# A change to a kernel

A Trainium2 kernel in Tile. Each change is traced through the code before it is run; then its result is given, and at the end why.

## The inputs

From the reference program:

~~~python
kernel_name = 'mk_recurrent_d2_jaxref_r8_8e7c6c'
~~~

The reference program's inputs, by name, type and shape:

~~~text
L0_attn_x: float32 [1, 2048, 128]
L0_attn_Wq: float32 [128, 128]
L0_attn_bq: float32 [128]
L0_attn_Wk: float32 [128, 128]
L0_attn_bk: float32 [128]
L0_attn_Wv: float32 [128, 128]
L0_attn_bv: float32 [128]
L0_ffn_Wqkv: float32 [384, 128]
L0_ffn_bqkv: float32 [384]
L0_ffn_Wo: float32 [128, 128]
L0_ffn_bo: float32 [128]
L0_ffn_g1: float32 [128]
L0_ffn_be1: float32 [128]
L0_ffn_g2: float32 [128]
L0_ffn_be2: float32 [128]
L0_ffn_Wg: float32 [8, 128]
L0_ffn_W1: float32 [8, 128, 512]
L0_ffn_b1: float32 [8, 512]
L0_ffn_W2: float32 [8, 512, 128]
L0_ffn_b2: float32 [8, 128]
L1_attn_W_qkv: float32 [128, 384]
L1_attn_W_out: float32 [128, 128]
L1_ffn_g1: float32 [128]
L1_ffn_g2: float32 [128]
L1_ffn_Wq: float32 [128, 128]
L1_ffn_Wkc: float32 [32, 128]
L1_ffn_Wvc: float32 [32, 128]
L1_ffn_Wo: float32 [128, 128]
L1_ffn_Wr: float32 [8, 128]
L1_ffn_expert_bias: float32 [8]
L1_ffn_sW1: float32 [128, 128]
L1_ffn_sW2: float32 [128, 128]
L1_ffn_sW3: float32 [128, 128]
L1_ffn_eW1: float32 [8, 128, 128]
L1_ffn_eW2: float32 [8, 128, 128]
L1_ffn_eW3: float32 [8, 128, 128]
~~~

## The kernel

This version passes the check below. Parts that the changes do not touch are left out, as marked.

~~~python
import math
from contextlib import ExitStack
import numpy as np
import concourse.bass as bass
import concourse.tile as tile
from concourse import mybir
from concourse.masks import make_identity
from concourse._compat import with_exitstack
F32 = mybir.dt.float32
F32R = mybir.dt.float32r
I32 = mybir.dt.int32
U8 = mybir.dt.uint8
AF = mybir.ActivationFunctionType
ALU = mybir.AluOpType
AX = mybir.AxisListType
PSUM = bass.MemoryType.PSUM
P = 128
T = 2048
NT = T // P
G = 4
NG = NT // G
GW = G * P
E = 8
FC = 4
H0 = 4
DK = P // H0
H1 = 16
HD = P // H1
CS = 64
NC = T // CS
GC = GW // CS
KR = 3 * DK + 2
NS = NT + E - 1
# ... lines 34 to 45 left out
ROWS = [("bo", P), ("g1", P), ("be1", P), ("g2", P), ("be2", P), ("bv", P)]
@with_exitstack
def two_layers(ctx: ExitStack, tc: tile.TileContext, a: dict, out: bass.AP):
    nc = tc.nc
    consts = ctx.enter_context(tc.tile_pool(name="consts", bufs=1))
    weights = ctx.enter_context(tc.tile_pool(name="weights", bufs=1))
# ... lines 52 to 66 stand in the diff
        eng.dma_start(t, a[name])
        lo = 0
        out = {}
        for part, w in parts:
            out[part] = t[:, lo : lo + w]
            lo += w
        return out
# ... lines 74 to 80 stand in the diff
        rows[name] = rows_t[:, lo : lo + w]
        lo += w
    load_x(2)
    wa0 = pack("attn0", nc.scalar, l0)
    load_x(3)
    ident = consts.tile([P, P], F32, tag="ident", name="ident")
    make_identity(nc, ident)
    causal = consts.tile([P, P], F32, tag="causal", name="causal")
    nc.gpsimd.memset(causal, 0.0)
    nc.gpsimd.affine_select(
        out=causal, in_=causal, compare_op=ALU.is_ge, fill=NEG, base=0,
        pattern=[[-1, P]], channel_multiplier=1,
# ... lines 93 to 95 left out
    nc.gpsimd.affine_select(
        out=before_t, in_=before_t, compare_op=ALU.is_gt, fill=0.0, base=0,
        pattern=[[1, P]], channel_multiplier=-1,
# ... lines 99 to 106 left out
    nc.gpsimd.iota(part_i, pattern=[[0, 1]], base=0, channel_multiplier=1)
# ... lines 108 to 110 left out
    nc.gpsimd.iota(first_i, pattern=[[P, NS]], base=0, channel_multiplier=0)
# ... lines 112 to 124 left out
    def rsqrt(ve, name):
# ... lines 126 to 129 left out
        nc.vector.tensor_scalar(
            r.bitcast(I32), ve.bitcast(I32), -0.5, float(0x5F3759DF), ALU.mult, ALU.add
        )
        nc.vector.tensor_scalar(vh, ve, -0.5, None, ALU.mult)
        for _ in range(3):
            nc.vector.tensor_tensor(t, r, r, ALU.mult)
            nc.vector.tensor_tensor(t, t, vh, ALU.mult)
            nc.vector.scalar_tensor_tensor(r, t, 1.5, r, ALU.add, ALU.mult)
# ... lines 138 to 157 stand in the diff
    def spread(row, shape=(P, G, P)):
        return row.unsqueeze(1).to_broadcast(list(shape))
    def first_of_largest(v, pool, name, nt=NT):
        mx = pool.tile([P, nt], F32, tag=f"fl_mx{nt}", name=f"flm_{name}", bufs=2)
        oh = pool.tile([P, nt, E], F32, tag=f"fl_oh{nt}", name=f"flo_{name}", bufs=2)
        cm = pool.tile([P, nt], F32, tag=f"fl_cm{nt}", name=f"flc_{name}", bufs=2)
        whole = [P, nt, E]
        nc.vector.tensor_reduce(mx, v, AX.X, ALU.max)
        nc.vector.tensor_tensor(oh, v, mx.unsqueeze(2).to_broadcast(whole), ALU.is_equal)
        nc.vector.tensor_tensor(oh, oh, rev.unsqueeze(1).to_broadcast(whole), ALU.mult)
        nc.vector.tensor_reduce(cm, oh, AX.X, ALU.max)
        nc.vector.tensor_tensor(oh, oh, cm.unsqueeze(2).to_broadcast(whole), ALU.is_equal)
        return mx, oh
    def gate_stream(z, s, g, th):
        sl = slice(g * G, (g + 1) * G)
        nc.scalar.activation(th, z[:, sl, :], AF.Tanh, scale=0.5)
        nc.vector.scalar_tensor_tensor(th, th, 1.0, z[:, sl, :], ALU.add, ALU.mult)
        nc.vector.scalar_tensor_tensor(th, th, 0.5, s[:, sl, :], ALU.mult, ALU.mult)
# ... lines 176 to 211 stand in the diff
            nc.tensor.matmul(
                ps[:, j, :], lhsT=xnT[:, n * P : (n + 1) * P], rhs=wf, start=False, stop=True
            )
        r, mr = factors(ps, range(G), 1e-5, f"y0_{g}")
        for j in range(G):
            nc.scalar.activation(
                y[:, g * G + j, :P], ps[:, j, :], AF.Identity,
                bias=mr[:, j : j + 1], scale=r[:, j : j + 1],
            )
    def f_lg(g):
        cols = slice(g * GW, (g + 1) * GW)
# ... lines 223 to 229 stand in the diff
                ps[:, j * E : (j + 1) * E], lhsT=yT[:, n * P : (n + 1) * P], rhs=wg0["wgT"],
                start=True, stop=True,
            )
        nc.vector.tensor_copy(
            lg[:, g * G : (g + 1) * G, :], ps[:, : G * E].rearrange("p (j e) -> p j e", j=G)
# ... lines 235 to 247 stand in the diff
                ps[:, j, :], lhsT=xnT[:, n * P : (n + 1) * P], rhs=wa0["wvT"],
# ... lines 249 to 271 stand in the diff
    cum = l0.tile([P, E * NT + 1], F32, tag="cum", name="cum")
    nc.gpsimd.memset(cum[:, 0:1], 0.0)
    nc.vector.tensor_tensor_scan(
        cum[:, 1:], ones_t, count[:, :P], 0.0, ALU.mult, ALU.add
    )
    lo_e = cum[:, 0 : E * NT].rearrange("p (e n) -> p e n", e=E)[:, :, 0]
    hi_e = cum[:, 1:].rearrange("p (e n) -> p e n", e=E)[:, :, NT - 1]
    room = small.tile([P, E], F32, tag="room", name="room")
# ... lines 280 to 288 left out
    whole = [P, NT, E]
# ... lines 290 to 317 left out
    owned = small.tile([P, NS], F32, tag="owned", name="owned")
    nc.vector.tensor_reduce(owned, owner, AX.X, ALU.add)
    nc.vector.tensor_scalar(owned, owned, float(E - 1), float(P), ALU.min, ALU.mult)
    wrow = l0.tile([P, NS], I32, tag="wrow", name="wrow")
    nc.vector.tensor_scalar(wrow, owned, part_f, None, ALU.add)
    def causal_scores(n):
        width = (n + 1) * P
# ... lines 325 to 334 stand in the diff
                nc.vector.tensor_tensor(d, d, causal, ALU.add)
            nc.vector.tensor_reduce(
                mx[:, i : i + 1], s[:, : hi - lo], AX.X, ALU.max, negate=len(parts) == 1
            )
            held.append((lo, hi, s))
        neg = mx[:, 0:1]
        if len(parts) > 1:
            neg = small.tile([P, 1], F32, tag="neg", name=f"neg{n}")
            nc.vector.tensor_reduce(neg, mx[:, : len(parts)], AX.X, ALU.max, negate=True)
        for lo, hi, s in held:
            nc.scalar.activation(pr[:, lo:hi], s[:, : hi - lo], AF.Exp, bias=neg)
# ... lines 346 to 360 stand in the diff
        turned = turn(0)
        for i, ks in enumerate(blocks):
            pt = turned
            if i + 1 < len(blocks):
                turned = turn(i + 1)
            yield
            for j, k in enumerate(ks):
                nc.tensor.matmul(
                    po[:, : P + 1], lhsT=pt[:, j * P : (j + 1) * P], rhs=val[:, k, :],
                    start=k == 0, stop=k == nk - 1,
                )
        rec = small.tile([P, 1], F32, tag="rec", name=f"rec{n}")
        nc.vector.reciprocal(rec, po[:, P : P + 1])
        nc.vector.scalar_tensor_tensor(
            s0[:, n, :], po[:, :P], rec, rows["bv"], ALU.mult, ALU.add
        )
# ... lines 377 to 390 stand in the diff
                break
    wts, xts, ids, hts = {}, {}, {}, {}
    def expert_weights(t):
        w = l0.tile([P, WROW], F32, tag="wt", name=f"wt{t}", bufs=WAHEAD + 1)
# ... lines 395 to 399 left out
    def expert_rows(t):
        k = min(G, NS - t)
        xr = l0.tile([P, G, P + 1], F32, tag="xr", name=f"xr{t}", bufs=3)
        nc.sync.dma_start(
            xr[:, :k, :],
            sorted_in[t * P : (t + k) * P, :].rearrange("(n p) d -> p n d", p=P),
# ... lines 406 to 412 stand in the diff
        nc.vector.tensor_scalar(
            xt[:, : k * P], tp[:, : k * P], wg0["g1"], wg0["be1"], ALU.mult, ALU.add
        )
        for j in range(k):
            xts[t + j] = xt[:, j * P : (j + 1) * P]
# ... lines 418 to 424 stand in the diff
                ps[:, f * P : (f + 1) * P], lhsT=w[:, f * P : (f + 1) * P], rhs=xts[t],
                start=True, stop=True,
# ... lines 427 to 433 left out
                    ht[:, f, :], ps[:, f * P : (f + 1) * P], bias, 0.0, ALU.add, ALU.max
                )
# ... lines 436 to 442 stand in the diff
                start=f == 0, stop=f == FC - 1,
            )
        o = l0.tile([P, P], F32, tag="eo", name=f"eos{t}", bufs=4)
        nc.vector.tensor_tensor(o, ps[:, :P], w[:, 2 * FC * P + FC :], ALU.add)
        apart(
            nc.gpsimd.indirect_dma_start(
                out=moe_d[:, :], out_offset=bass.IndirectOffsetOnAxis(ap=ids.pop(t), axis=0),
# ... lines 450 to 453 left out
    ca = causal_rows()
# ... lines 455 to 458 left out
    for t in range(NS + 1):
        if t < NS:
            if t % G == 0:
                expert_turn(t, *rowsx)
                if t + G < NS:
                    rowsx = expert_rows(t + G)
            if t + WAHEAD < NS:
                expert_weights(t + WAHEAD)
            expert_first(t)
        if t >= 1:
# ... lines 469 to 476 stand in the diff
        nc.vector.tensor_tensor(y2[:, sl, :], y2[:, sl, :], spread(rows["be1"]), ALU.add)
    for g in range(NG):
        nc.sync.dma_start(
            moe[:, g * G : (g + 1) * G, :],
            moe_d[g * GW : (g + 1) * GW, :].rearrange("(n p) d -> p n d", p=P),
        )
    def z_group(g):
        sl = slice(g * G, (g + 1) * G)
        nc.gpsimd.tensor_tensor(moe[:, sl, :], moe[:, sl, :], y2[:, sl, :], ALU.add)
        tiles = list(range(g * G, (g + 1) * G))
        r, mr = factors(moe, tiles, 1e-5, f"z0_{g}")
        for i, n in enumerate(tiles):
            scale_shift(moe[:, n, :], moe[:, n, :], r[:, i : i + 1], mr[:, i : i + 1])
        yield
# ... lines 491 to 521 stand in the diff
            nc.tensor.transpose(tp[:, j * P : (j + 1) * P], src[:, j, :], ident)
        if scale is not None:
            nc.vector.tensor_scalar(dst, tp, scale, None, ALU.mult)
        else:
            evac(i, dst, tp)
    def onto_tokens(ps, lhs, w, width):
        for j in range(G):
            nc.tensor.matmul(
                ps[:, j * width : (j + 1) * width], lhsT=lhs[:, j * P : (j + 1) * P], rhs=w,
                start=True, stop=True,
# ... lines 532 to 569 stand in the diff
        mr = small.tile([P, 2, G], F32, tag="mr8", name=f"mr_x1_{g}")
        nc.vector.scalar_tensor_tensor(
            mr, mv[:, :, 0].unsqueeze(1).to_broadcast([P, 2, G]), -1.0,
            r.rearrange("p (i j) -> p i j", i=2), ALU.mult, ALU.mult,
        )
        nx = row(f"nx_{g}").rearrange("p (j d) -> p j d", j=G)
        for j in range(G):
            nc.gpsimd.tensor_scalar(
                nx[:, j, :], xs[:, g * G + j, :], r[:, G + j : G + j + 1], mr[:, 1, j : j + 1],
                ALU.mult, ALU.add,
            )
        for j in range(G):
            nc.gpsimd.tensor_scalar(
# ... lines 583 to 603 stand in the diff
        (hmask, [[-HD, H1]], 1, HD),
        (sel1, [[1, GW]], -CS, CS),
    ):
        nc.gpsimd.memset(m, 1.0)
        nc.gpsimd.affine_select(
            out=m, in_=m, compare_op=ALU.is_ge, fill=0.0, base=0,
            pattern=pattern, channel_multiplier=cm,
        )
        nc.gpsimd.affine_select(
            out=m, in_=m, compare_op=ALU.is_ge, fill=0.0, base=w - 1,
            pattern=[[-pattern[0][0], pattern[0][1]]], channel_multiplier=-cm,
        )
    late_f = a1.tile([P, CS], F32, tag="late_f", name="late_f")
    late = a1.tile([P, CS], U8, tag="late", name="late")
    nc.gpsimd.memset(late_f, 1.0)
    for c in range(2):
        v = late_f[c * CS : (c + 1) * CS, :]
        nc.gpsimd.affine_select(
            out=v, in_=v, compare_op=ALU.is_gt, fill=0.0, base=0,
            pattern=[[1, CS]], channel_multiplier=-1,
        )
    nc.vector.tensor_copy(late, late_f)
    masked = a1.tile([P, 1], F32, tag="masked", name="masked")
    nc.gpsimd.memset(masked, -65000.0)
    vbs = []
    for b in range(2):
        vb = a1.tile([P, GC, H1 // 2, 2, HD + 1], F32, tag=f"vb{b}", name=f"vb{b}")
        nc.gpsimd.memset(vb, 0.0)
        for i in range(2):
            nc.gpsimd.memset(vb[i * CS : (i + 1) * CS, :, :, i, HD : HD + 1], 1.0)
        vbs.append(vb)
    cumk = a1.tile([P, NC + 1], F32, tag="cumk", name="cumk")
    cumv = a1.tile([P, NC + 1], F32, tag="cumv", name="cumv")
    nc.vector.memset(cumk[:, 0:1], 0.0)
    nc.vector.memset(cumv[:, 0:1], 0.0)
# ... lines 639 to 644 stand in the diff
        nc.tensor.matmul(ps, lhsT=wqkv1[:, 0:P], rhs=xnT[g], start=True, stop=True)
        nc.scalar.mul(qT, ps, HD**-0.5)
        yield
        ps = bank(f"k1_{g}")
        nc.tensor.matmul(ps, lhsT=wqkv1[:, P : 2 * P], rhs=xnT[g], start=True, stop=True)
        nc.scalar.copy(kT, ps)
        xsum = small.tile([P, GC], F32, tag="xsum", name=f"xsum{g}", bufs=2)
        nc.vector.tensor_reduce(xsum, xnT[g].rearrange("p (c k) -> p c k", k=CS), AX.X, ALU.add)
        yield
        ps = bank(f"m1_{g}")
# ... lines 655 to 668 left out
        ck = a1.tile([P, GC, H1], F32, tag="ckm", name=f"ckm{g}", bufs=2)
# ... lines 670 to 675 left out
        for b in range(2):
            ps = ps_ck.tile([P, G, H1 // 2, 2, HD], F32, tag="ck", name=f"vv_{g}_{b}")
# ... lines 678 to 684 left out
            for i in range(2):
                half = slice(i * CS, (i + 1) * CS)
                nc.scalar.copy(vb[half, b * G : (b + 1) * G, :, i, 0:HD], ps[half, :, :, i, :])
            yield
        tp = bank(f"tp_cv{g}")
        nc.tensor.transpose(tp[:GC, :P], cumv[:, c0 : c0 + GC], ident)
        cv = a1.tile([GC, P], F32, tag="cv", name=f"cv{g}", bufs=2)
        nc.vector.tensor_scalar(cv, tp[:GC, :P], 0.5, None, ALU.mult)
        yield
        return qT, kT, vb, ck, cv
    def chunk_scores(n, have):
        qT, kT = have[0], have[1]
        prs = []
        for b in range(2):
            s = ps_ck.tile(whole, F32, tag="ck", name=f"ls{n}_{b}")
            for i in range(2):
                c = (2 * n + i) % GC
                kx = a1.tile(whole, F32, tag="kx", name=f"kx{n}_{b}_{i}", bufs=4)
                nc.gpsimd.tensor_tensor(
                    kx, kT[:, c * CS : (c + 1) * CS].unsqueeze(1).to_broadcast(whole),
                    hmask[:, b * 8 : (b + 1) * 8].unsqueeze(2).to_broadcast(whole), ALU.mult,
                )
                nc.tensor.matmul(
                    s[i * CS : (i + 1) * CS], lhsT=qT[:, c * CS : (c + 1) * CS], rhs=kx,
                    start=True, stop=True,
                )
            nc.vector.copy_predicated(
                s, late.unsqueeze(1).to_broadcast(whole), masked.unsqueeze(2).to_broadcast(whole)
            )
            mx = small.tile([P, H1 // 2], F32, tag="lmx", name=f"lmx{n}_{b}")
            nc.vector.tensor_reduce(mx, s, AX.X, ALU.max, negate=True)
            pr = a1.tile(whole, F32, tag="lp", name=f"lp{n}_{b}", bufs=4)
            for h in range(H1 // 2):
                nc.scalar.activation(pr[:, h, :], s[:, h, :], AF.Exp, bias=mx[:, h : h + 1])
            prs.append(pr)
            yield
        return prs
    def chunk_close(n, prs, have):
        qT, _, vb, ck, cv = have
        pts = []
        for b in range(2):
            tp = ps_ck.tile([P, G, P], F32, tag="ck", name=f"ltp{n}_{b}")
            for j in range(G):
                nc.tensor.transpose(tp[:, j, :], prs[b][:, 2 * j : 2 * j + 2, :], ident)
            pt = a1.tile([P, G, P], F32, tag="lpt", name=f"lpt{n}_{b}", bufs=3)
# ... lines 730 to 733 left out
        po = bank(f"lo{n}")
        for i in range(2):
            c = (2 * n + i) % GC
            half = slice(i * CS, (i + 1) * CS)
# ... lines 738 to 769 left out
    def chunk_out(g):
        tiles = slice(g * G, (g + 1) * G)
# ... lines 772 to 776 left out
    def chunked():
        before = None
        for g in range(NG):
            have = yield from chunk_group(g)
            for n in range(g * G, (g + 1) * G):
                prs = yield from chunk_scores(n, have)
                if before is not None:
                    yield from chunk_close(*before)
                    if before[0] % G == G - 1:
                        yield from chunk_out(before[0] // G)
                before = (n, prs, have)
        yield from chunk_close(*before)
# ... lines 789 to 804 stand in the diff
        neg = neg.rearrange("p h j -> p (h j)")
        nc.vector.tensor_copy(nhl[:, 0, :], neg)
        nc.vector.tensor_tensor(nhl[:, 1, :], neg, nhl[:, 0, :].bitcast(F32), ALU.subtract)
        yield
        tp = bank(f"tp_n{b}")
        rows = 2 * H0 * G
        nc.tensor.transpose(
            tp[:rows, :P], nhl.rearrange("p i r -> p (i r)").bitcast(F32), ident
        )
# ... lines 814 to 820 stand in the diff
    exs, boths, accs, sums, raw, oTs = {}, {}, {}, {}, {}, {}
    def scores_of(i, h):
        b, k = steps[i]
        if h % 2 == 0:
# ... lines 825 to 831 stand in the diff
        b, k = steps[i]
        if k == 0:
            accs[b] = bank(f"av2{b}", ps_av, "av2")
        for h in range(H0):
            nc.tensor.matmul(
                accs[b][h * DK : (h + 1) * DK, :], lhsT=val[:, k, :], rhs=exs[i, h // 2][:, h % 2, :],
                start=k == 0, stop=k == NT - 1,
            )
        if k == NT - 1:
            raw[b] = row(f"oT2_{b}")
            nc.vector.tensor_copy(raw[b], accs.pop(b))
        if k % 2 == 1:
            boths[i] = []
            for h in range(2):
                both = f1.tile([P, 2, GW], F32, tag="both", name=f"both{b}_{k}_{h}", bufs=3)
                nc.gpsimd.tensor_tensor(both, exs.pop((i - 1, h)), exs.pop((i, h)), ALU.add)
                boths[i].append(both)
# ... lines 849 to 886 left out
    def route(g):
        sl = slice(g * G, (g + 1) * G)
        ps = onto_tokens(bank(f"ao2_{g}"), oTs.pop(g), f1_woT, P)
        nc.vector.tensor_tensor(xn[:, sl, :], ps, xn[:, sl, :], ALU.add)
        yield
        mv = moments(xn, list(range(g * G, (g + 1) * G)), f"r2_{g}")
        ms = small.tile([P, G], F32, tag="ms", name=f"ms_r2_{g}")
        nc.vector.tensor_tensor(ms, mv[:, :, 0], mv[:, :, 0], ALU.mult)
        nc.vector.tensor_tensor(ms, ms, mv[:, :, 1], ALU.add)
        nc.vector.tensor_scalar(ms, ms, 1e-6, None, ALU.add)
        r = rsqrt(ms, f"r2_{g}")
        nx = row(f"nx2_{g}").rearrange("p (j d) -> p j d", j=G)
        for j in range(G):
            nc.vector.tensor_scalar(
# ... lines 901 to 907 stand in the diff
        lg = small.tile([P, G, E], F32, tag="lg1", name=f"lg1s_{g}")
        nc.vector.tensor_tensor(lg, ps, spread(wl1["eb"], (P, G, E)), ALU.add)
        yield
        comb = first_two(g, lg)
        yield
        tp = bank(f"tp_c{g}")
# ... lines 914 to 982 stand in the diff
            if k == 0 and b + 1 < NG:
                pk = peaks(b + 1)
            for h in range(H0):
                scores_of(i, h)
                if h == 1 or h == 3:
                    turns(pk, 2 + (k % 4 == 0))
                    turns(ck, 1)
        if 0 <= i - 1 < len(steps):
# ... lines 991 to 999 stand in the diff
    f1 = {k[7:]: v for k, v in d.items() if k.startswith("L1_ffn_")}
    a0 = {k[8:]: v for k, v in d.items() if k.startswith("L0_attn_")}
    parts = {
        "gate0": {
            "wv": f0["Wqkv"][2 * P : 3 * P], "woT": f0["Wo"].T, "wgT": f0["Wg"].T,
            "bv": col(f0["bqkv"][2 * P : 3 * P]), "g1": col(f0["g1"]), "be1": col(f0["be1"]),
# ... lines 1006 to 1021 left out
    rows = {
# ... lines 1023 to 1062 left out
~~~

## The check

Each version is built for the chip and then run in the instruction-level simulator with its race detector on. The run must end, and the outputs must be finite and agree with the reference within bounds. A version can fail by a data race, a semaphore race, a deadlock, NaN or inf, wrong values, a read of memory that it has not written, or a refusal by the build. The simulator fills memory that was never written with NaN and refuses most reads of bytes that still belong to an earlier tile. Tile gives a tile its slot at its first write; tiles of one tag take their slots in the order in which the code first writes them, while other ready work may be reordered; a deadlock over slots is found when the kernel is built.

## Change 1, to the kernel above

~~~diff
--- before.py
+++ after.py
@@ -52,15 +52,16 @@
     keep = ctx.enter_context(tc.tile_pool(name="keep", bufs=1))
     small = ctx.enter_context(tc.tile_pool(name="small", bufs=4))
     dram = ctx.enter_context(tc.tile_pool(name="dram", bufs=1, space=bass.MemoryType.DRAM))
-    pss = ctx.enter_context(ExitStack())
-    ps_0 = pss.enter_context(tc.tile_pool(name="ps_0", bufs=8, space=PSUM))
+    ps_av = ctx.enter_context(tc.tile_pool(name="ps_av", bufs=1, space=PSUM))
+    ps_ck = ctx.enter_context(tc.tile_pool(name="ps_ck", bufs=6, space=PSUM))
     xs = keep.tile([P, NT, P], F32, tag="xs", name="xs")
     x_in = a["x"].rearrange("(n p) d -> p n d", p=P)
     def load_x(g):
         sl = slice(g * G, (g + 1) * G)
         nc.sync.dma_start(xs[:, sl, :], x_in[:, sl, :])
-    l0s = ExitStack()
-    l0 = l0s.enter_context(tc.tile_pool(name="l0", bufs=1))
+    c0s, l0s = ExitStack(), ExitStack()
+    c0 = c0s.enter_context(tc.tile_pool(name="c0", bufs=1))
+    l0 = l0s.enter_context(tc.tile_pool(name="l0", bufs=1, side="right"))
     def pack(name, eng, pool):
         parts = PACKS[name]
         t = pool.tile([P, sum(w for _, w in parts)], F32, tag=name, name=name)
@@ -74,7 +75,7 @@
     load_x(0)
     wg0 = pack("gate0", nc.scalar, l0)
     load_x(1)
-    rows_t = l0.tile([P, sum(w for _, w in ROWS)], F32, tag="rows", name="rows")
+    rows_t = c0.tile([P, sum(w for _, w in ROWS)], F32, tag="rows", name="rows")
     nc.scalar.dma_start(rows_t, a["rows"].partition_broadcast(P))
     rows, lo = {}, 0
     for name, w in ROWS:
@@ -138,20 +139,20 @@
         return r
     def factors(src, tiles, eps, name):
         mv = moments(src, tiles, name)
-        ve = small.tile([P, G], F32, tag="rs_ve", name=f"ve_{name}")
+        ve = small.tile([P, len(tiles)], F32, tag="rs_ve", name=f"ve_{name}")
         nc.vector.tensor_scalar(ve, mv[:, :, 1], eps, None, ALU.add)
         r = rsqrt(ve, name)
-        mr = small.tile([P, G], F32, tag="mr", name=f"mr_{name}", bufs=6)
+        mr = small.tile([P, len(tiles)], F32, tag="mr", name=f"mr_{name}", bufs=6)
         nc.vector.scalar_tensor_tensor(mr, mv[:, :, 0], -1.0, r, ALU.mult, ALU.mult)
         return r, mr
     def scale_shift(dst, src, r, mr):
         nc.gpsimd.tensor_scalar(dst, src, r, mr, ALU.mult, ALU.add)
-    def bank0(name):
-        return ps_0.tile([P, GW], F32, tag="b", name=name)
+    def bank(name, pool=None, tag="ck"):
+        return (pool or ps_ck).tile([P, GW], F32, tag=tag, name=name)
     def by_tile(ps):
         return ps.rearrange("p (j d) -> p j d", j=G)
     def transposed(src, g, name):
-        tp = bank0(f"tp_{name}_{g}")
+        tp = bank(f"tp_{name}_{g}")
         for j in range(G):
             nc.tensor.transpose(tp[:, j * P : (j + 1) * P], src[:, g * G + j, :P], ident)
         return tp
@@ -176,36 +177,36 @@
         nc.vector.tensor_tensor(xs[:, sl, :], xs[:, sl, :], th, ALU.add)
     wf = l0.tile([P, P], F32, tag="wf", name="wf")
     bf = l0.tile([1, P], F32, tag="bf", name="bf")
-    ps = bank0("wf_ps")
+    ps = bank("wf_ps")
     nc.tensor.matmul(ps[:, :P], lhsT=wg0["wv"], rhs=wg0["woT"], start=True, stop=True)
     nc.vector.tensor_tensor(wf, ps[:, :P], ident, ALU.add)
-    ps = bank0("bf_ps")
+    ps = bank("bf_ps")
     nc.tensor.matmul(ps[:1, :P], lhsT=wg0["bv"], rhs=wg0["woT"], start=True, stop=True)
     nc.vector.tensor_tensor(bf, ps[:1, :P], rows["bo"][:1, :], ALU.add)
     bq_s = l0.tile([P, 1], F32, tag="bq_s", name="bq_s")
     nc.vector.tensor_scalar(bq_s, wa0["bq"], 1.0 / math.sqrt(P), None, ALU.mult)
     xn = l0.tile([P, NT, P], F32, tag="xn", name="xn0")
     xnT = l0.tile([P, T], F32, tag="xnT", name="xnT0")
-    y = l0.tile([P, NT, P + 1], F32, tag="y", name="y0")
+    y = c0.tile([P, NT, P + 1], F32, tag="y", name="y0")
     yT = l0.tile([P, T], F32, tag="yT", name="yT0")
     lg = l0.tile([P, NT, E], F32, tag="lg", name="lg0")
-    qT = l0.tile([P, T], F32, tag="qT", name="qT0")
-    kT = l0.tile([P, T], F32, tag="kT", name="kT0")
-    val = l0.tile([P, NT, P + 1], F32, tag="val", name="val0")
-    s0 = l0.tile([P, NT, P], F32, tag="s0", name="s0")
+    qT = c0.tile([P, T], F32, tag="qT", name="qT0")
+    kT = c0.tile([P, T], F32, tag="kT", name="kT0")
+    val = c0.tile([P, NT, P + 1], F32, tag="val", name="val0")
+    s0 = c0.tile([P, NT, P], F32, tag="s0", name="s0")
     nc.gpsimd.memset(val[:, :, P : P + 1], 1.0)
     nc.gpsimd.iota(
         y[:, :, P : P + 1].bitcast(I32), pattern=[[P, NT]], base=0, channel_multiplier=1
     )
-    def f_x(g):
-        tiles = list(range(g * G, (g + 1) * G))
-        r, mr = factors(xs, tiles, 1e-5, f"x0_{g}")
+    def f_x(i):
+        tiles = list(range(i * NT // 2, (i + 1) * NT // 2))
+        r, mr = factors(xs, tiles, 1e-5, f"x0_{i}")
         for i, n in enumerate(tiles):
             scale_shift(xn[:, n, :], xs[:, n, :], r[:, i : i + 1], mr[:, i : i + 1])
     def f_y(g):
         cols = slice(g * GW, (g + 1) * GW)
         nc.scalar.copy(xnT[:, cols], transposed(xn, g, "xn0"))
-        ps = by_tile(bank0(f"y0_{g}"))
+        ps = by_tile(bank(f"y0_{g}"))
         for j in range(G):
             n = g * G + j
             nc.tensor.matmul(ps[:, j, :], lhsT=ones_t[:1, :], rhs=bf, start=True, stop=False)
@@ -223,7 +224,7 @@
         nc.scalar.activation(
             yT[:, cols], transposed(y, g, "y0"), AF.Identity, bias=wg0["be1"], scale=wg0["g1"]
         )
-        ps = bank0(f"lg0_{g}")
+        ps = bank(f"lg0_{g}")
         for j in range(G):
             n = g * G + j
             nc.tensor.matmul(
@@ -235,13 +236,13 @@
         )
     def f_qkv(g):
         cols = slice(g * GW, (g + 1) * GW)
-        ps = bank0(f"q0_{g}")
+        ps = bank(f"q0_{g}")
         nc.tensor.matmul(ps, lhsT=wa0["wqT"], rhs=xnT[:, cols], start=True, stop=True)
         nc.scalar.activation(qT[:, cols], ps, AF.Identity, bias=bq_s, scale=1.0 / math.sqrt(P))
-        ps = bank0(f"k0_{g}")
+        ps = bank(f"k0_{g}")
         nc.tensor.matmul(ps, lhsT=wa0["wkT"], rhs=xnT[:, cols], start=True, stop=True)
         nc.scalar.activation(kT[:, cols], ps, AF.Identity, bias=wa0["bk"])
-        ps = by_tile(bank0(f"v0_{g}"))
+        ps = by_tile(bank(f"v0_{g}"))
         for j in range(G):
             n = g * G + j
             nc.tensor.matmul(
@@ -249,23 +250,28 @@
                 start=True, stop=True,
             )
         nc.scalar.copy(val[:, g * G : (g + 1) * G, 0:P], ps)
+    f_x(0)
+    f_x(1)
     for s in range(NG + 2):
-        for lag, f in ((2, f_lg), (1, f_y), (0, f_x)):
+        for lag, f in ((2, f_lg), (0, f_y), (1, f_qkv)):
             if 0 <= s - lag < NG:
                 f(s - lag)
     sorted_in = dram.tile([SLOTS, P + 1], F32, tag="sorted_in", name="sorted_in")
     moe_d = dram.tile([T + SLOTS, P], F32, tag="moe_d", name="moe_d")
-    blank = l0.tile([P, NS, P + 1], F32, tag="blank", name="blank")
-    nc.gpsimd.memset(blank, 0.0)
-    nc.gpsimd.iota(
-        blank[:, :, P : P + 1].bitcast(I32), pattern=[[P, NS]], base=T, channel_multiplier=1
-    )
-    nc.sync.dma_start(sorted_in.rearrange("(n p) d -> p n d", p=P), blank)
+    slots = sorted_in.rearrange("(n p) d -> p n d", p=P)
+    for lo, hi in ((0, 12), (12, NS)):
+        blank = c0.tile([P, 12, P + 1], F32, tag="probs", name=f"blank{lo}", bufs=2)
+        nc.gpsimd.memset(blank, 0.0)
+        nc.gpsimd.iota(
+            blank[:, :, P : P + 1].bitcast(I32), pattern=[[P, 12]], base=T + lo * P,
+            channel_multiplier=1,
+        )
+        nc.sync.dma_start(slots[:, lo:hi, :], blank[:, : hi - lo, :])
     _, sel = first_of_largest(lg, l0, "g0")
     sel2 = sel.rearrange("p n e -> p (n e)")
-    ahead = bank0("ahead")
+    ahead = bank("ahead")
     nc.tensor.matmul(ahead[:, :P], lhsT=before_t, rhs=sel2, start=True, stop=True)
-    count = bank0("count")
+    count = bank("count")
     nc.tensor.matmul(
         count[:, :P], lhsT=ones_t, rhs=sel.rearrange("p n e -> p e n"), start=True, stop=True
     )
@@ -325,10 +331,10 @@
         q = qT[:, n * P : (n + 1) * P]
         parts = [(lo, min(lo + GW, width)) for lo in range(0, width, GW)]
         mx = small.tile([P, NG], F32, tag="mx", name=f"mx{n}")
-        pr = l0.tile([P, T], F32, tag="probs", name=f"probs{n}", bufs=2)
+        pr = c0.tile([P, T], F32, tag="probs", name=f"probs{n}", bufs=2)
         held = []
         for i, (lo, hi) in enumerate(parts):
-            s = bank0(f"s{n}_{i}")
+            s = bank(f"s{n}_{i}")
             nc.tensor.matmul(s[:, : hi - lo], lhsT=q, rhs=kT[:, lo:hi], start=True, stop=True)
             if hi == width:
                 d = s[:, hi - lo - P : hi - lo]
@@ -346,15 +352,15 @@
         return pr
     def causal_close(n, pr):
         nk = n + 1
-        po = bank0(f"av{n}")
+        po = bank(f"av{n}", ps_av, ("av2", "to2")[n % 2])
         blocks = [list(range(lo, min(lo + G, nk))) for lo in range(0, nk, G)]
         def turn(i):
-            tp = bank0(f"pt{n}_{i}")
+            tp = bank(f"pt{n}_{i}")
             for j, k in enumerate(blocks[i]):
                 nc.tensor.transpose(
                     tp[:, j * P : (j + 1) * P], pr[:, k * P : (k + 1) * P], ident
                 )
-            pt = l0.tile([P, GW], F32, tag="pt", name=f"pts{n}_{i}", bufs=3)
+            pt = c0.tile([P, GW], F32, tag="pt", name=f"pts{n}_{i}", bufs=3)
             w = len(blocks[i]) * P
             evac(i + 1, pt[:, :w], tp[:, :w])
             return pt
@@ -377,14 +383,15 @@
     def causal_rows():
         before = None
         for n in range(NT):
-            if n % G == 0:
-                f_qkv(n // G)
             pr = causal_scores(n)
             yield
             if before is not None:
                 yield from causal_close(*before)
+                closed.append(before[0])
             before = (n, pr)
         yield from causal_close(*before)
+        closed.append(before[0])
+    closed = []
     def turns(gen, n):
         for _ in range(n):
             if next(gen, "end") == "end":
@@ -406,7 +413,7 @@
         )
         return xr, k
     def expert_turn(t, xr, k):
-        tp = bank0(f"xt{t}")
+        tp = bank(f"xt{t}")
         for j in range(k):
             nc.tensor.transpose(tp[:, j * P : (j + 1) * P], xr[:, j, :P], ident)
         xt = l0.tile([P, GW], F32, tag="xt", name=f"xts{t}", bufs=2)
@@ -418,7 +425,7 @@
             ids[t + j] = xr[:, j, P : P + 1].bitcast(I32)
     def expert_first(t):
         w = wts[t]
-        ps = bank0(f"eh{t}")
+        ps = bank(f"eh{t}")
         ht = l0.tile([P, FC, P], F32, tag="ht", name=f"ht{t}", bufs=2)
         for f in range(FC):
             nc.tensor.matmul(
@@ -436,7 +443,7 @@
         hts[t] = ht
     def expert_second(t):
         w, ht = wts.pop(t), hts.pop(t)
-        ps = bank0(f"eo{t}")
+        ps = bank(f"eo{t}")
         for f in range(FC):
             nc.tensor.matmul(
                 ps[:, :P], lhsT=ht[:, f, :], rhs=w[:, (FC + f) * P : (FC + f + 1) * P],
@@ -469,8 +476,9 @@
             expert_second(t - 1)
         if t % 2 == 0:
             turns(ca, 1)
-    moe = l0.tile([P, NT, P], F32, tag="xn", name="moe")
-    y2 = l0.tile([P, NT, P], F32, tag="y2", name="y2")
+    l0s.close()
+    moe = c0.tile([P, NT, P], F32, tag="moe", name="moe")
+    y2 = c0.tile([P, NT, P], F32, tag="y2", name="y2")
     for g in range(NG):
         sl = slice(g * G, (g + 1) * G)
         nc.vector.tensor_tensor(y2[:, sl, :], y[:, sl, :P], spread(rows["g1"]), ALU.mult)
@@ -491,31 +499,24 @@
         nc.vector.tensor_tensor(moe[:, sl, :], moe[:, sl, :], spread(rows["g2"]), ALU.mult)
         nc.gpsimd.tensor_tensor(moe[:, sl, :], moe[:, sl, :], spread(rows["be2"]), ALU.add)
         yield
-        th = l0.tile([P, G, P], F32, tag="th", name=f"th0_{g}", bufs=2)
+        while len(closed) < (g + 1) * G:
+            turns(ca, 1)
+        th = c0.tile([P, G, P], F32, tag="th", name=f"th0_{g}", bufs=2)
         gate_stream(moe, s0, g, th)
         yield
-    for g in range(NG):
-        for _ in z_group(g):
-            turns(ca, 4)
-    turns(ca, 1000)
-    l0s.close()
     wl1 = pack("layer1", nc.sync, weights)
     wqkv1, wout1 = wl1["wqkv"], wl1["wout"]
     f1_wqT, f1_wkc, f1_wvcT, f1_woT = wl1["wqT"], wl1["wkcT"], wl1["wvcT"], wl1["woT"]
     f1_g1, f1_g2, f1_wrT = wl1["g1"], wl1["g2"], wl1["wrT"]
-    pss.close()
     xn = keep.tile([P, NT, P], F32, tag="xn1", name="xn1")
     s1 = keep.tile([P, NT, P], F32, tag="s1", name="s1")
     comb_d = dram.tile([NG, E, GW], F32, tag="comb_d", name="comb_d")
     parts_d = dram.tile([NG, 2, P, GW], F32, tag="parts_d", name="parts_d")
-    f1 = ctx.enter_context(tc.tile_pool(name="f1", bufs=1))
-    a1 = ctx.enter_context(tc.tile_pool(name="a1", bufs=1))
-    ps_av = ctx.enter_context(tc.tile_pool(name="ps_av", bufs=1, space=PSUM))
-    ps_ck = ctx.enter_context(tc.tile_pool(name="ps_ck", bufs=5, space=PSUM))
-    def bank(name, pool=None, tag="ck"):
-        return (pool or ps_ck).tile([P, GW], F32, tag=tag, name=name)
+    r1 = ctx.enter_context(tc.tile_pool(name="r1", bufs=1, side="right", reuse_waits="tile"))
+    a1s = ExitStack()
+    a1 = a1s.enter_context(tc.tile_pool(name="a1", bufs=1, side="right", reuse_waits="tile"))
     def row(name, dtype=F32):
-        return f1.tile([P, GW], dtype, tag="row", name=name, bufs=11)
+        return r1.tile([P, GW], dtype, tag="row", name=name, bufs=9)
     def flip(dst, src, name, scale=None, i=0):
         tp = bank(f"tp_{name}")
         for j in range(G):
@@ -532,38 +533,22 @@
             )
         return ps[:, : G * width].rearrange("p (j w) -> p j w", j=G)
     xnT, nx2T, nxT = {}, {}, {}
-    qs = f1.tile([KR, NG, H0, GW], F32R, tag="qs", name="qs")
-    ks = f1.tile([KR, T], F32R, tag="ks", name="ks")
+    qs = {0: r1.tile([KR, H0, GW], F32R, tag="qs0", name="qs0")}
+    ks = r1.tile([KR, T], F32R, tag="ks", name="ks")
     nc.gpsimd.memset(ks[3 * DK :, :].bitcast(F32), 1.0)
-    val = f1.tile([P, NT, DK], F32, tag="val", name="val2")
+    val = r1.tile([P, NT, DK], F32, tag="val", name="val2")
     ones = ones_t[:, :DK]
-    def queries(g):
-        ps = bank(f"q2_{g}")
-        nc.tensor.matmul(ps, lhsT=f1_wqT, rhs=nxT.pop(g), start=True, stop=True)
-        scale = 1.0 / math.sqrt(DK)
-        qh, ql = row(f"qh_{g}", F32R), row(f"ql_{g}", F32R)
-        nc.scalar.mul(qh, ps, scale)
-        nc.vector.scalar_tensor_tensor(ql, ps, scale, qh.bitcast(F32), ALU.mult, ALU.subtract)
-        if g == 0:
-            for h in range(H0):
-                part = slice(h * DK, (h + 1) * DK)
-                for i, t in enumerate((qh, qh, ql)):
-                    nc.sync.dma_start(
-                        qs[i * DK : (i + 1) * DK, g, h, :].bitcast(F32), t[part, :].bitcast(F32)
-                    )
-            return
-        for i, t in enumerate((qh, ql)):
-            nc.sync.dma_start(parts_d[g, i], t.bitcast(F32))
+    def load_queries(g):
         for i, j in enumerate((0, 0, 1)):
             nc.sync.dma_start(
-                qs[i * DK : (i + 1) * DK, g, :, :].bitcast(F32),
+                qs[g][i * DK : (i + 1) * DK, :, :].bitcast(F32),
                 parts_d[g, j].rearrange("(h k) t -> k h t", h=H0),
             )
-    for g in range(NG):
+    def front(g):
         cols = slice(g * GW, (g + 1) * GW)
         tiles = slice(g * G, (g + 1) * G)
         mv = moments(xs, list(range(g * G, (g + 1) * G)), f"x1_{g}")
-        ve = small.tile([P, 2 * G], F32, tag="rs_ve8", name=f"ve_x1_{g}")
+        ve = small.tile([P, 2 * G], F32, tag="rs_ve", name=f"ve_x1_{g}")
         nc.vector.tensor_scalar(ve[:, :G], mv[:, :, 1], 1e-5, None, ALU.add)
         nc.vector.tensor_scalar(ve[:, G:], mv[:, :, 1], 1.0 + 1e-6, 1e-11, ALU.mult, ALU.add)
         r = rsqrt(ve, f"x1_{g}")
@@ -583,21 +568,30 @@
                 xn[:, g * G + j, :], xs[:, g * G + j, :], r[:, j : j + 1], mr[:, 0, j : j + 1],
                 ALU.mult, ALU.add,
             )
-        nxT[g] = row(f"nxT_{g}")
-        flip(nxT[g], nx, f"nx_{g}", scale=f1_g1)
+        yield
+        nxT = row(f"nxT_{g}")
+        flip(nxT, nx, f"nx_{g}", scale=f1_g1)
         ps = bank(f"k2_{g}")
-        nc.tensor.matmul(ps[: 3 * DK, :], lhsT=f1_wkc, rhs=nxT[g], start=True, stop=True)
+        nc.tensor.matmul(ps[: 3 * DK, :], lhsT=f1_wkc, rhs=nxT, start=True, stop=True)
         nc.scalar.copy(ks[: 3 * DK, cols], ps[: 3 * DK, :])
         low = slice(DK, 2 * DK)
         nc.vector.tensor_tensor(ks[low, cols], ps[low, :], ks[low, cols].bitcast(F32), ALU.subtract)
-        nc.scalar.copy(val[:, tiles, :], onto_tokens(bank(f"v2_{g}"), nxT[g], f1_wvcT, DK))
+        yield
+        ps = bank(f"q2_{g}")
+        nc.tensor.matmul(ps, lhsT=f1_wqT, rhs=nxT, start=True, stop=True)
+        scale = 1.0 / math.sqrt(DK)
+        qh, ql = row(f"qh_{g}", F32R), row(f"ql_{g}", F32R)
+        nc.scalar.mul(qh, ps, scale)
+        nc.vector.scalar_tensor_tensor(ql, ps, scale, qh.bitcast(F32), ALU.mult, ALU.subtract)
+        for i, t in enumerate((qh, ql)):
+            nc.sync.dma_start(parts_d[g, i], t.bitcast(F32))
         if g == 0:
-            queries(0)
-    for g in range(NG):
-        xnT[g] = keep.tile([P, GW], F32, tag="xT", name=f"xnT1_{g}", bufs=NG + 1)
-        flip(xnT[g], xn[:, g * G : (g + 1) * G, :], f"xn1_{g}", i=1)
-    for g in range(1, NG):
-        queries(g)
+            load_queries(0)
+        yield
+        nc.scalar.copy(val[:, tiles, :], onto_tokens(bank(f"v2_{g}"), nxT, f1_wvcT, DK))
+        xnT[g] = keep.tile([P, GW], F32, tag="xT", name=f"xnT1_{g}", bufs=NG)
+        flip(xnT[g], xn[:, tiles, :], f"xn1_{g}", i=1)
+        yield
     hmask = a1.tile([P, H1], F32, tag="hmask", name="hmask")
     sel1 = a1.tile([GC, GW], F32, tag="sel1", name="sel1")
     for m, pattern, cm, w in (
@@ -639,6 +633,8 @@
     whole = [P, H1 // 2, CS]
     def chunk_group(g):
         c0 = g * GC
+        while g not in xnT:
+            yield
         qT = a1.tile([P, GW], F32, tag="qT", name=f"qT1_{g}", bufs=2)
         kT = a1.tile([P, GW], F32, tag="kT", name=f"kT1_{g}", bufs=2)
         ps = bank(f"q1_{g}")
@@ -789,16 +785,17 @@
         yield from chunk_out(NG - 1)
     def peaks(b):
         mx = small.tile([P, H0, G, NG], F32, tag="mx2", name=f"mx2_{b}", bufs=2)
-        for h in range(H0):
+        for i, h in [(i, h) for i in range(NG) for h in range(H0)]:
+            while i not in xnT:
+                yield
             for j in range(G):
-                q = qs[: 3 * DK, b, h, j * P : (j + 1) * P]
-                for i in range(NG):
-                    s = bank(f"pk{b}_{h}_{j}_{i}")
-                    nc.tensor.matmul(
-                        s, lhsT=q, rhs=ks[: 3 * DK, i * GW : (i + 1) * GW], start=True, stop=True
-                    )
-                    nc.vector.tensor_reduce(mx[:, h, j, i : i + 1], s, AX.X, ALU.max)
-                    yield
+                q = qs[b][: 3 * DK, h, j * P : (j + 1) * P]
+                s = bank(f"pk{b}_{h}_{j}_{i}")
+                nc.tensor.matmul(
+                    s, lhsT=q, rhs=ks[: 3 * DK, i * GW : (i + 1) * GW], start=True, stop=True
+                )
+                nc.vector.tensor_reduce(mx[:, h, j, i : i + 1], s, AX.X, ALU.max)
+                yield
         neg = small.tile([P, H0, G], F32, tag="neg2", name=f"neg2_{b}", bufs=2)
         nhl = small.tile([P, 2, H0 * G], F32R, tag="nhl", name=f"nhl_{b}", bufs=2)
         nc.vector.tensor_reduce(neg, mx, AX.X, ALU.max, negate=True)
@@ -814,7 +811,7 @@
         nt = small.tile([rows, P], F32R, tag="nt", name=f"nt_{b}", bufs=2)
         nc.vector.tensor_copy(nt, tp[:rows, :P])
         nc.sync.dma_start(
-            qs[3 * DK :, b, :, :].rearrange("i h (j q) -> i (h j) q", q=P).bitcast(F32),
+            qs[b][3 * DK :, :, :].rearrange("i h (j q) -> i (h j) q", q=P).bitcast(F32),
             nt.bitcast(F32),
         )
     steps = [(b, k) for b in range(NG) for k in range(NT)]
@@ -825,7 +822,7 @@
             exs[i, h // 2] = f1.tile([P, 2, GW], F32, tag="ex", name=f"ex{b}_{k}_{h}", bufs=7)
         s = bank(f"st{b}_{k}_{h}")
         nc.tensor.matmul(
-            s, lhsT=ks[:, k * P : (k + 1) * P], rhs=qs[:, b, h, :], start=True, stop=True
+            s, lhsT=ks[:, k * P : (k + 1) * P], rhs=qs[b][:, h, :], start=True, stop=True
         )
         nc.scalar.activation(exs[i, h // 2][:, h % 2, :], s, AF.Exp)
     def values_of(i):
@@ -901,7 +898,7 @@
                 nx[:, j, :], xn[:, g * G + j, :], r[:, j : j + 1], None, ALU.mult
             )
         yield
-        nx2T[g] = keep.tile([P, GW], F32, tag="xT", name=f"nx2T_{g}", bufs=NG + 1)
+        nx2T[g] = keep.tile([P, GW], F32, tag="xT", name=f"nx2T_{g}", bufs=NG)
         flip(nx2T[g], nx, f"nx2_{g}", scale=f1_g2)
         yield
         ps = onto_tokens(bank(f"lg1_{g}"), nx2T[g], f1_wrT, E)
@@ -914,69 +911,27 @@
         for j in range(G):
             nc.tensor.transpose(tp[:E, j * P : (j + 1) * P], comb[:, j, :], ident)
         ct = small.tile([E, GW], F32, tag="ct", name=f"ct{g}", bufs=2)
-        nc.vector.tensor_scalar(ct, tp[:E, :], 0.5, None, ALU.mult)
+        nc.vector.tensor_copy(ct, tp[:E, :])
         nc.sync.dma_start(comb_d[g], ct)
         yield
-    def expert_in(g, e):
-        w = f1.tile([P, 3, P], F32, tag="ew", name=f"ew{g}_{e}", bufs=3)
-        nc.sync.dma_start(w, a["f1_experts"][:, e])
-        c = None
-        if e > 0:
-            c = row(f"cb{g}_{e}")
-            nc.sync.dma_start(c, comb_d[g, e - 1].partition_broadcast(P))
-        return w, c
-    def experts(g):
-        acc = bank(f"eo1_{g}", ps_av, "eo1")
-        def close(e, w, h):
-            nc.tensor.matmul(acc, lhsT=w[:, 2, :], rhs=h, start=e == 0, stop=e == E)
-        ready = [expert_in(g, 0), expert_in(g, 1)]
-        before = None
-        for e in range(E + 1):
-            w, c = ready.pop(0)
-            if e + 2 <= E:
-                ready.append(expert_in(g, e + 2))
-            gate = bank(f"g{g}_{e}")
-            nc.tensor.matmul(gate, lhsT=w[:, 0, :], rhs=nx2T[g], start=True, stop=True)
-            up = bank(f"u{g}_{e}")
-            nc.tensor.matmul(up, lhsT=w[:, 1, :], rhs=nx2T[g], start=True, stop=True)
-            h = row(f"h1_{g}_{e}")
-            nc.scalar.activation(h, gate, AF.Tanh, scale=0.5)
-            nc.vector.scalar_tensor_tensor(h, h, 1.0, gate, ALU.add, ALU.mult)
-            if e == 0:
-                nc.vector.scalar_tensor_tensor(h, h, 0.5, up, ALU.mult, ALU.mult)
-            else:
-                nc.vector.tensor_tensor(h, h, up, ALU.mult)
-                nc.gpsimd.tensor_tensor(h, h, c, ALU.mult)
-            yield
-            if before is not None:
-                close(*before)
-                yield
-            before = (e, w, h)
-        close(*before)
-        sl = slice(g * G, (g + 1) * G)
-        moe = row(f"moe1_{g}")
-        nc.scalar.copy(moe, acc)
-        yield
-        tp = ps_ck.tile([P, G, P], F32, tag="ck", name=f"tp_moe{g}")
-        for j in range(G):
-            nc.tensor.transpose(tp[:, j, :], moe[:, j * P : (j + 1) * P], ident)
-        nc.vector.tensor_tensor(xn[:, sl, :], tp, xn[:, sl, :], ALU.add)
-        yield
-        th = row(f"th_{g}").rearrange("p (j d) -> p j d", j=G)
-        gate_stream(xn, s1, g, th)
-        nc.sync.dma_start(out.rearrange("(n p) d -> p n d", p=P)[:, sl, :], xs[:, sl, :])
-    def gates():
-        for g in range(NG):
-            while g not in oTs:
-                yield
-            yield from route(g)
-            yield from experts(g)
-    ck = chunked()
-    pk = peaks(0)
+    ck, pk = chunked(), peaks(0)
+    for g in range(NG):
+        for _ in z_group(g):
+            turns(ca, 2)
+            turns(pk, 2)
+        for _ in front(g):
+            turns(ca, 2)
+            turns(pk, 2)
+    turns(ca, 1000)
+    c0s.close()
+    f1 = ctx.enter_context(tc.tile_pool(name="f1", bufs=1, reuse_waits="tile"))
+    for g in range(1, NG):
+        qs[g] = f1.tile([KR, H0, GW], F32R, tag=f"qs{g}", name=f"qs{g}")
+        load_queries(g)
     for i in range(NG * H0 * G + 2):
         turns(pk, 1)
         turns(ck, 1)
-    ga = gates()
+    ta = iter(())
     for i in range(len(steps) + 3):
         if i < len(steps):
             b, k = steps[i]
@@ -991,9 +946,56 @@
             values_of(i - 1)
         if 0 <= i - 3 < len(steps) and steps[i - 3][1] % 2 == 1:
             totals_of(i - 3)
-        turns(ga, 2)
+            if steps[i - 3][1] == NT - 1:
+                ta = route(steps[i - 3][0])
+        if i < len(steps):
+            turns(ta, 1)
     turns(ck, 1000)
-    turns(ga, 1000)
+    a1s.close()
+    turns(ta, 100)
+    mo = ctx.enter_context(tc.tile_pool(name="mo", bufs=1, side="right", reuse_waits="tile"))
+    f1_w = mo.tile([P, E + 1, 3, P], F32, tag="f1_w", name="f1_w")
+    for lo in range(0, E + 1, 3):
+        nc.sync.dma_start(f1_w[:, lo : lo + 3], a["f1_experts"][:, lo : lo + 3])
+    def expert(g, e):
+        if e > 0:
+            c = mo.tile([P, GW], F32, tag="cb", name=f"cb{g}_{e}", bufs=3)
+            nc.sync.dma_start(c, comb_d[g, e - 1].partition_broadcast(P))
+        gate = bank(f"g{g}_{e}")
+        nc.tensor.matmul(gate, lhsT=f1_w[:, e, 0, :], rhs=nx2T[g], start=True, stop=True)
+        up = bank(f"u{g}_{e}")
+        nc.tensor.matmul(up, lhsT=f1_w[:, e, 1, :], rhs=nx2T[g], start=True, stop=True)
+        h = mo.tile([P, GW], F32, tag="h1", name=f"h1_{g}_{e}", bufs=4)
+        nc.scalar.activation(h, gate, AF.Silu)
+        nc.vector.tensor_tensor(h, h, up, ALU.mult)
+        if e > 0:
+            nc.gpsimd.tensor_tensor(h, h, c, ALU.mult)
+        return h
+    def second(g, e, h):
+        if e == 0:
+            accs[g] = bank(f"eo1_{g}", ps_av, ("av2", "to2")[g % 2])
+        nc.tensor.matmul(accs[g], lhsT=f1_w[:, e, 2, :], rhs=h, start=e == 0, stop=e == E)
+        if e < E:
+            return
+        sl = slice(g * G, (g + 1) * G)
+        m = mo.tile([P, GW], F32, tag="h1", name=f"moe1_{g}", bufs=4)
+        nc.scalar.copy(m, accs.pop(g))
+        tp = ps_ck.tile([P, G, P], F32, tag="ck", name=f"tp_moe{g}")
+        for j in range(G):
+            nc.tensor.transpose(tp[:, j, :], m[:, j * P : (j + 1) * P], ident)
+        nc.vector.tensor_tensor(xn[:, sl, :], tp, xn[:, sl, :], ALU.add)
+        nc.scalar.activation(xn[:, sl, :], xn[:, sl, :], AF.Silu)
+        nc.vector.tensor_tensor(xn[:, sl, :], xn[:, sl, :], s1[:, sl, :], ALU.mult)
+        nc.vector.tensor_tensor(xs[:, sl, :], xs[:, sl, :], xn[:, sl, :], ALU.add)
+        nc.sync.dma_start(out.rearrange("(n p) d -> p n d", p=P)[:, sl, :], xs[:, sl, :])
+    before = []
+    for g in range(NG):
+        for e in range(E + 1):
+            before.append((g, e, expert(g, e)))
+            if len(before) > 2:
+                second(*before.pop(0))
+    for b in before:
+        second(*b)
 def _layout(d):
     col = lambda b: b.reshape(P, 1)
     f0 = {k[7:]: v for k, v in d.items() if k.startswith("L0_ffn_")}
~~~

### Trace

1. The diff, hunk by hunk.
 - Pools: `ps_0` (8 banks) becomes `ps_av` (bufs 1) and `ps_ck` (bufs 6). SBUF gains `c0` on the left, and `l0` moves to the right.
 - `rows_t` moves to `c0`. `factors` sizes `ve` and `mr` by `len(tiles)`. `bank0` becomes `bank`, tag "ck".
 - `y`, `qT`, `kT`, `val`, `s0`, `probs` and `pt` move to `c0`. `f_x` covers 8 tiles, and `f_qkv` runs in the lag loop.
 - `blank` becomes two 12-tile pieces under tag "probs". `po` alternates tags "av2" and "to2".
 - `causal_rows` loses `f_qkv` and appends to `closed`.
 - `l0s.close()` comes before `moe` and `y2`. `z_group` turns `ca` until enough rows are closed. The loop `for g in range(NG): for _ in z_group(g)` with `turns(ca, 1000)` leaves its old place.
 - `r1`, `a1` and later `f1` replace the old pools. `qs` is a dict. `val` is rebound from `r1`. `front` is a generator.
 - `peaks` loops group first. `xT` has `NG` buffers.
 - `ct` is copied without 0.5. The experts are rewritten with Silu after the attention, under pool `mo`.

2. PSUM banks. The printed `ps_av` tags were "av2" and "eo1"; "to2" appears as a tag in the new lines. Old: 5 + 3 = 8 if "to2" existed. New: 6 + 2 = 8. Each tile is [128, 512] fp32, 2 KiB, one bank, and the Trainium skill's PSUM page gives 8 banks. The count fits.

3. Can six "ck" slots deadlock in `causal_scores`? At n=0 it holds 1 bank, at n=7 it holds 2, at n=15 it holds 4. All are read by the Exp activations before the function returns, so no bank is held across a yield. `turn(i)` evacuates at once. Six suffice.

4. Front of layer 0. `f_x(0)` takes tiles 0..7 and `f_x(1)` tiles 8..15; `ve` and `mr` are [128, 8]. `moments` is left out, so its shape for eight tiles is not visible. In the lag loop s=0 runs `f_y(0)`; s=1 runs `f_y(1)`, `f_qkv(0)`; s=4 runs `f_lg(2)`, `f_qkv(3)`; s=5 runs `f_lg(3)`. `f_qkv(g)` follows `f_y(g)`, which writes `xnT[:, cols]`. All of the old `val`, `qT` and `kT` is thus written before `causal_rows` starts.

5. `blank`. With NS = 16+8-1 = 23, pieces are 0..12 and 12..23; the second stores `blank[:, :11, :]`. Bases are T and T+1536, matching T+128·n. A piece is 12·129·4 = 6192 bytes inside an 8192-byte slot. Tile orders the reuse by `probs`.

6. Silu against the old arithmetic. Old: (tanh(z/2)+1)·z·up·c with c scaled by 0.5. New: silu(z)·up·c with `tensor_copy(ct, ...)`; silu(z) = 0.5·z·(1+tanh(z/2)). The factors agree, for e=0 too. The final gate agrees likewise. The Trainium skill's ScalarE page lists `Silu`.

7. `xT` with four buffers: `nx2T_0` needs `xnT[0]` released. `ck` gets 66 turns before the main loop and two per step, so chunk group 0's reads are traced well before step 19, when `route(0)` starts (i-3 = 15 is its trigger, i = 18). `route(3)` runs under `turns(ta, 100)`, after `turns(ck, 1000)`. No wait points forward in the printed code.

8. Which generators are still alive when names are rebound? Old order: the `z_group` loop, then `turns(ca, 1000)`, then `val = f1.tile(...)`. New order: `val = r1.tile([P, NT, DK], F32, tag="val", name="val2")`, then the definitions, then the loop with `turns(ca, 2)`, then `turns(ca, 1000)`.

9. Is `ca` finished by the rebinding? It yields once per `causal_scores` (16) plus once per block of each close: 4·(1+2+3+4) = 40, so 56 yields. The expert loop runs t = 0..23 and gives `turns(ca, 1)` on even t: 12 turns. Lines 455 to 458 are left out and might give more, but `while len(closed) < (g + 1) * G` and the retained `turns(ca, 1000)` expect it unfinished. By twelve turns the yields are n=0:1, n=1:1, close 0:1, n=2:1, close 1:1, n=3:1, close 2:1, n=4:1, close 3:1, n=5:1, close 4:2; it is suspended inside close 4.

10. Which `val` does the suspended close read? `causal_close(n, pr)` has no `val` parameter and no assignment to it; it reads `rhs=val[:, k, :]`. `val` is a local of `two_layers`, and nested functions see its current binding when the line runs. Every close run after the rebinding therefore gets `val2`, [128, 16, 32], and not `val0`, [128, 16, 129].

11. Following it: in `z_group(0)`, the first yield leads to `turns(ca, 2)`. The close issues `nc.tensor.matmul(po[:, : P + 1], lhsT=pt[...], rhs=val[:, k, :], ...)`. The output has 129 columns; the moving operand now has 32. The Trainium skill's TensorE page states `lhsT.T @ rhs`, so a [128,128] stationary with [128,32] moving gives 32 columns. An output of 129 does not match.

12. If the builder let that through, what then? `val2` is written only by `nc.scalar.copy(val[:, tiles, :], ...)` in `front(g)`, after `z_group(0)`. At the first such matmul no byte of `val2` has been written, so it would read unwritten memory. Either path fails. The same check on other names: `qT` and `kT` in `chunk_group` are local, `rows` in `peaks` is local, `c0 = g * GC` is local, and `xn` is not used by `ca`. `values_of` wants `val2`, which it gets.

13. SBUF space: `c0` is 3072 + 2·8256 + 3·8192 + 16384 + 6144 + 2·8192 + 4096 = 87168 bytes. `r1` is 18432 + 8192 + 8192 + 2048 = 36864. `keep` is 32768. Printed `a1` tiles come to roughly 44.7 KB. `small`, `consts` and `weights` are left out in whole or part, so the total cannot be formed; it looks tight.

14. Weighing. The late-bound `val` is met on every schedule, since it arises while the program is traced. The first effect is a matmul whose 32-column moving operand meets a 129-column output, which a builder's operand check would be expected to refuse. Failing that, unwritten memory is read. The forecast is a refusal at build, with an unwritten read as the alternative.

Verdict before the run: the build refuses it (chance of passing: 5 in 100).

### Result

The version was refused by the build.

~~~text
AssertionError: matmul output free dimension mismatch: expected 32 (rhs free dimension), but got 129
  line 920, in two_layers: turns(ca, 2)
  line 397, in turns: if next(gen, "end") == "end":
  line 389, in causal_rows: yield from causal_close(*before)
  line 374, in causal_close: nc.tensor.matmul(
~~~

## Trying a fix

Steps 10 and 11 found it: the message's 32 is the rhs width of `val2`, DK = 128 // 4, and its 129 is the P + 1 columns of `po`. Binding `val` as a default when `causal_close` is defined keeps `val0` for every close.

~~~diff
--- before.py
+++ after.py
@@ -351,5 +351,5 @@
             nc.scalar.activation(pr[:, lo:hi], s[:, : hi - lo], AF.Exp, bias=neg)
         return pr
-    def causal_close(n, pr):
+    def causal_close(n, pr, val=val):
         nk = n + 1
         po = bank(f"av{n}", ps_av, ("av2", "to2")[n % 2])
~~~

At the definition `val` names `val0`, whose rows have 129 columns, and both callers pass two arguments, so the default holds; `front` and `values_of` still get `val2`. No tile or slot is added. The printed names that `causal_scores` and `causal_close` read are otherwise not rebound. What remains is what the refusal hid: SBUF space with `c0`, `r1` and `a1` open together, tile order in the left-out lines, and `Silu`. Chance of passing: 77 in 100.

The patched version was refused by the build.

~~~text
ValueError: Not enough space for pool "a1" with 43.71875 kb per partition, max_allocated=0 in MemoryType.SB. There was 36.03125 kb per partition left
  Pool allocated at kernel.py:517
  line 1060, in kernel: two_layers(tc, aps, out)
~~~

### A second try, on top of the first

The first fault is gone: the matmul is accepted, and a second fault that it hid now shows. Pool `a1` needs 43.71875 kb, or 44768 bytes, and 36.03125 kb is left, so 7872 bytes are missing. The change opens `r1` and `a1` while `c0` is still open, which holds `y` and, new in it, `moe` and `y2` of 16 * 128 * 4 = 8192 bytes each. A repair there must free at least 7872 bytes. `y2` is `y` scaled and shifted, and no printed line reads columns 0 to P - 1 of `y` after that, so `y2` can be a view of `y`, written in place. `qT`, `kT`, `val` and `s0` cannot be shared, as `ca` still uses them; opening `a1` later would mean moving its tiles too.

~~~diff
--- before.py
+++ after.py
@@ -479,5 +479,5 @@
     l0s.close()
     moe = c0.tile([P, NT, P], F32, tag="moe", name="moe")
-    y2 = c0.tile([P, NT, P], F32, tag="y2", name="y2")
+    y2 = y[:, :, :P]
     for g in range(NG):
         sl = slice(g * G, (g + 1) * G)
~~~

Dropping the 8 kb tile leaves 44.03125 kb for 43.71875. The first pass now reads and writes the same elements of `y`, and Tile orders it after the sends that read `y`, provided the left-out `apart` keeps that order. `f1` later gets about 77.4 kb; its printed tiles take 64, and left-out ones may add more. PSUM order and `Silu` are also untested, so the doubt is moderate. Chance of passing: 70 in 100.

The patched version passed the check.

The run confirms both repairs together: the widths agree, and `a1` and later `f1` fit. It proves neither hunk alone, and the patched version was not run on a chip. The default cures the late binding and the view cures the shortage. The scaling pass must now wait for earlier reads of `y`; the overlap of attention with `front` stays. What `apart` does rests on left-out lines.

## Why change 1 failed

Two rules decide the case. A nested function looks up an enclosing variable when the line runs, while a default is evaluated at the `def`; this is Python's rule for closures and defaults. The kernel before the change drained the generator with `turns(ca, 1000)` before the name was rebound, which protected the same matmul.

The second rule is about space: pools open at the same time need disjoint bytes of each partition, and closing one gives its bytes to pools opened later. Before the change, `l0s.close()` stood ahead of the opening of `f1` and `a1`, so the layer 0 tiles in `l0` were never counted together with those of `f1` and `a1`. The change made the two layers overlap, and with that `c0` had to coexist with `r1` and `a1`. Making `y2` a view is sound because its first pass reads and writes the same elements, and the later printed readers want only the scaled values.

On a chip. The build refuses this version, so no program exists and nothing reaches a chip.

The trace in hindsight. The forecast of a refusal was right. Steps 8 to 11 decided it: order of rebinding, unfinished generator, closure lookup and the two widths. Recounted: 16 + 40 = 56 yields, 12 printed turns, and the twelfth ends in close 4. That exact position rests on the left-out lines 455 to 458; the message confirms only that a close issued the matmul under `turns(ca, 2)`.

The result settles the doubt in steps 12 and 14 whether the builder compares the widths. Step 12's alternative, a read of unwritten `val2`, was not run; in the patched version the closes keep `val0`.

Step 13 left the space total open and called it tight. The first try's run settled it: with the first fault gone, `a1` did not fit. The patched version's pass also bears out the bank count of step 2 and the use of `Silu` in step 6 under this check.

To carry over. When a change keeps a generator running past code that used to follow its last turn, check each enclosing variable the generator reads for a later rebinding, and compare the new tensor's shape and writer with the ones it expects. Then add up the pools that now stay open together, since one refusal can hide the next.
